# A change to a kernel

A Trainium2 kernel in Tile for eight cores. Each change is traced through the code before it is run; then its result is given, and at the end why.

## The inputs

From the reference program:

~~~python
kernel_name = 'mk_prb_d1_jaxref_r8_e9d5bd'
_drawn_inputs = setup_float32
def setup_float32(seed: int=0):
    np.random.seed(seed)
    _w = jnp.asarray
    def _L0_attn_setup():
        import jax, jax.numpy as jnp
        import numpy as np
        EMB, KDIM, B, S = (128, 64, 8, 256)
        key = jax.random.key(0)
        kx, kq, kk, kv1, kv2 = jax.random.split(key, 5)
        def xavier(k, shape):
            fan_in, fan_out = shape
            lim = (6.0 / (fan_in + fan_out)) ** 0.5
            return jax.random.uniform(k, shape, jnp.float32, -lim, lim)
        return {'x': jax.random.normal(kx, (B, S, EMB), jnp.float32), 'w_q': xavier(kq, (EMB, KDIM)), 'w_k': xavier(kk, (EMB, KDIM)), 'w_v1': xavier(kv1, (EMB, KDIM)), 'w_v2': xavier(kv2, (KDIM, EMB))}
    _L0_attn_in = _L0_attn_setup()
    def _L0_ffn_setup():
        import jax, jax.numpy as jnp
        import numpy as np
        E = 16
        H = 128
        F = 256
        TOP_K = 1
        B, S = (2, 128)
        key = jax.random.key(0)
        ks = jax.random.split(key, 7)
        s = 0.02
        return {'hidden_states': jax.random.normal(ks[0], (B, S, H), jnp.float32), 'w_router': jax.random.normal(ks[1], (E, H), jnp.float32) * s, 'gate_up_proj': jax.random.normal(ks[2], (E, H, 2 * F), jnp.float32) * s, 'down_proj': jax.random.normal(ks[3], (E, F, H), jnp.float32) * s, 'w_gate': jax.random.normal(ks[4], (F, H), jnp.float32) * s, 'w_up': jax.random.normal(ks[5], (F, H), jnp.float32) * s, 'w_down': jax.random.normal(ks[6], (H, F), jnp.float32) * s}
    _L0_ffn_in = _L0_ffn_setup()
    _d = {'L0_attn_x': _L0_attn_in['x'], 'L0_attn_w_q': _L0_attn_in['w_q'], 'L0_attn_w_k': _L0_attn_in['w_k'], 'L0_attn_w_v1': _L0_attn_in['w_v1'], 'L0_attn_w_v2': _L0_attn_in['w_v2'], 'L0_ffn_w_router': _L0_ffn_in['w_router'], 'L0_ffn_gate_up_proj': _L0_ffn_in['gate_up_proj'], 'L0_ffn_down_proj': _L0_ffn_in['down_proj'], 'L0_ffn_w_gate': _L0_ffn_in['w_gate'], 'L0_ffn_w_up': _L0_ffn_in['w_up'], 'L0_ffn_w_down': _L0_ffn_in['w_down']}
    _x0 = _d['L0_attn_x']
    _d['L0_attn_x'] = jax.random.normal(jax.random.fold_in(jax.random.key(0), 1), (4, 1024, 128), dtype=_x0.dtype)
    del _x0
    return _d
def setup_float32(seed=0):
    import zlib
    import numpy as np
    out = dict(_drawn_inputs(seed))
    spreads = {}
    factors = {'L0_ffn_w_router': 8.0,
     'L0_ffn_gate_up_proj': 8.0,
     'L0_ffn_down_proj': 8.0,
     'L0_ffn_w_gate': 6.961,
     'L0_ffn_w_up': 6.905,
     'L0_ffn_w_down': 6.879}
    for name, (base, spread) in spreads.items():
        noise = np.random.default_rng([zlib.crc32(name.encode()), seed]).standard_normal(out[name].shape)
        drawn = base * np.exp(spread * noise) if base else spread * noise
        out[name] = jnp.asarray(drawn.astype(out[name].dtype))
    for name, factor in factors.items():
        out[name] = (out[name] * factor).astype(out[name].dtype)
    return out
def setup_inputs():
    return {k: jnp.asarray(v).astype(jnp.bfloat16) for k, v in setup_float32(0).items()}
~~~

## The kernel

This version passes the check below.

~~~python
import concourse.bass as bass
import concourse.tile as tile
from concourse import mybir
from concourse.libnrt import (
    PhysicalAddress,
    get_dma_mask_from_physical,
    logical_to_physical_core_id,
)
F32 = mybir.dt.float32
BF = mybir.dt.bfloat16
I16 = mybir.dt.int16
I32 = mybir.dt.int32
ACT = mybir.ActivationFunctionType
OP = mybir.AluOpType
AX = mybir.AxisListType
NEG = -1.0e30
EPS = 1e-5
MAGIC = 12582912.0
def input_shard_spec():
    return {"L0_attn_x": (("core_a", "core_b"), None, None)}
def kernel(tc, ins, outs):
    nc = tc.nc
    x = ins["L0_attn_x"]
    out = outs[0]
    import contextlib
    with contextlib.ExitStack() as st:
        cst = st.enter_context(tc.sbuf_pool(name="cst", bufs=1))
        wk = st.enter_context(tc.sbuf_pool(name="wk", bufs=1))
        ps = st.enter_context(tc.psum_pool(name="ps", bufs=4))
        ps2 = st.enter_context(tc.psum_pool(name="ps2", bufs=2))
        st.enter_context(
            tc.manual_schedule(
                engines={
                    mybir.EngineType.PE, mybir.EngineType.Activation, mybir.EngineType.DVE,
                    mybir.EngineType.SP, mybir.EngineType.Pool,
                }
            )
        )
        uid = [0]
        def bank(dtype=F32, shape=(128, 512)):
            uid[0] += 1
            return ps.tile(list(shape), dtype, name=f"bk{uid[0]}", tag="bk")
        def warm(dst, n):
            for _ in range(n):
                nc.tensor.matmul(dst, ones[:], ones[:], start=True, stop=True)
        def pair(dtype=F32, w=512):
            uid[0] += 1
            return ps2.tile([128, 2, w], dtype, name=f"pr{uid[0]}", tag="pr")
        def sb(name, shape, dtype=BF):
            return wk.tile(list(shape), dtype, name=name)
        xa = sb("xa", [128, 4, 2, 128])
        nc.sync.dma_start(out=xa[:], in_=x[0].rearrange("(j p two) e -> p j two e", two=2, p=128))
        wr = sb("wr", [16, 128])
        nc.scalar.dma_start(out=wr[:], in_=ins["L0_ffn_w_router"][:, :])
        nc.scalar.preload_act_table_set("natural_log_exp_and_others")
        wqkv = sb("wqkv", [128, 3, 64])
        nc.sync.dma_start(out=wqkv[:, 0, :], in_=ins["L0_attn_w_q"][:, :])
        nc.sync.dma_start(out=wqkv[:, 1, :], in_=ins["L0_attn_w_k"][:, :])
        nc.sync.dma_start(out=wqkv[:, 2, :], in_=ins["L0_attn_w_v1"][:, :])
        wv2 = sb("wv2", [64, 128])
        nc.sync.dma_start(out=wv2[:], in_=ins["L0_attn_w_v2"][:, :])
        wsh = sb("wsh", [128, 6, 128])
        nc.sync.dma_start(
            out=wsh[:, 0:2, :], in_=ins["L0_ffn_w_gate"].rearrange("(p c) h -> p c h", c=2)
        )
        nc.sync.dma_start(
            out=wsh[:, 2:4, :], in_=ins["L0_ffn_w_up"].rearrange("(p c) h -> p c h", c=2)
        )
        wdn = sb("wdn", [128, 256])
        nc.sync.dma_start(out=wdn[:], in_=ins["L0_ffn_w_down"][:, :])
        Wg = sb("Wg", [128, 16, 512])
        Wd = sb("Wd", [128, 16, 256])
        nc.sync.dma_start(
            out=Wg[:], in_=ins["L0_ffn_gate_up_proj"].rearrange("e h f -> h e f")
        )
        nc.sync.dma_start(
            out=Wd[:].rearrange("p e (c h) -> p e c h", c=2),
            in_=ins["L0_ffn_down_proj"].rearrange("e (p c) h -> p e c h", c=2),
        )
        gat = [wk.tile([128, 4, 2, 128], BF, name=f"gat{j}") for j in range(4)]
        for j in range(4):
            nc.vector.memset(gat[j][:], 0.0)
        hv = nc.vector.partition_id() % 2
        ha = nc.scalar.partition_id() % 2
        hp = nc.gpsimd.partition_id() % 2
        def mk(name, shape, dtype, fill):
            t = cst.tile(list(shape), dtype, name=name)
            nc.gpsimd.memset(t[:], fill)
            return t
        ones = mk("ones", [128, 128], BF, 1.0)
        idb = cst.tile([128, 128], BF, name="idb")
        nc.gpsimd.affine_select(idb[:], ones[:], [[-1, 128]], OP.is_equal, 0.0, base=0, channel_multiplier=1)
        cen = cst.tile([128, 128], BF, name="cen")
        nc.gpsimd.memset(cen[:], -1.0 / 128)
        nc.gpsimd.affine_select(cen[:], cen[:], [[-1, 128]], OP.not_equal, 127.0 / 128, base=0, channel_multiplier=1)
        one1 = mk("one1", [128, 1], F32, 1.0)
        rst = mk("rst", [128, 4, 16], F32, 1.0)
        nc.gpsimd.memset(rst[:, :, 0:1], 0.0)
        lt = cst.tile([128, 128], BF, name="lt")
        nc.gpsimd.affine_select(lt[:], ones[:], [[1, 128]], OP.is_gt, 0.0, base=0, channel_multiplier=-1)
        base8 = cst.tile([128, 4, 16], BF, name="base8")
        nc.gpsimd.iota(base8[:], [[0, 4], [8, 16]], base=0, channel_multiplier=0, allow_small_or_imprecise_dtypes=True)
        npc = cst.tile([128, 1], F32, name="npc")
        nc.gpsimd.iota(npc[0:64, :], [[0, 1]], base=0, channel_multiplier=-1, allow_small_or_imprecise_dtypes=True)
        nc.gpsimd.iota(npc[64:128, :], [[0, 1]], base=-1024, channel_multiplier=-1, allow_small_or_imprecise_dtypes=True)
        zer = mk("zer", [128, 128], BF, 0.0)
        mm = cst.tile([128, 2, 128], BF, name="mm")
        nc.gpsimd.affine_select(mm[:, 0, :], zer[:], [[-1, 128]], OP.is_gt, NEG, base=0, channel_multiplier=1)
        nc.gpsimd.affine_select(mm[:, 1, :], zer[:], [[-1, 128]], OP.is_ge, NEG, base=0, channel_multiplier=1)
        mo = cst.tile([128, 128], BF, name="mo")
        nc.gpsimd.tensor_copy(mo[:], mm[:, bass.ds(hp, 1), :].rearrange("p o k -> p (o k)"))
        vv = cst.tile([128, 8, 128], BF, name="vv")
        av = pair()
        wm = av[:, 1, 0:128]
        warm(wm, 15)
        t_wr = bank(BF, (128, 1024))
        nc.tensor.transpose(t_wr[:, 0:16], wr[:], idb[0:16, 0:16])
        xo = sb("xo", [128, 4, 128])
        xt = sb("xt", [128, 4, 128])
        nc.vector.tensor_copy(xo[:], xa[:, :, bass.ds(hv, 1), :].rearrange("p j o e -> p j (o e)"))
        nc.scalar.copy(xt[:], xa[:, :, bass.ds(1 - ha, 1), :].rearrange("p j o e -> p j (o e)"))
        srcs = (xo, xt)
        def two(name, shape, dtype=F32):
            return [sb(f"{name}{u}", shape, dtype) for u in range(2)]
        bs, dd, d2, m2, sv, var, lnv, rs, nmr = (
            two(n, [128, 4, 6] if n == "bs" else [128, 4])
            for n in ("bs", "dd", "d2", "m2", "sv", "var", "lnv", "rs", "nmr")
        )
        xs = two("xs", [128, 4, 128], BF)
        xn = xs[0]
        xnT = two("xnT", [128, 4, 128], BF)
        def bn(u, j):
            nc.vector.bn_stats(bs[u][:, j, :], srcs[u][:, j, :])
        def stat(u, k):
            b = bs[u]
            if k == 0:
                nc.vector.tensor_sub(dd[u][:], b[:, :, 1], b[:, :, 4])
                nc.vector.scalar_tensor_tensor(sv[u][:], b[:, :, 2], 128 * EPS, b[:, :, 5], OP.add, OP.add)
            elif k == 1:
                nc.vector.scalar_tensor_tensor(d2[u][:], dd[u][:], 0.25, dd[u][:], OP.mult, OP.mult)
            elif k == 2:
                nc.vector.scalar_tensor_tensor(var[u][:], sv[u][:], 1.0 / 128, d2[u][:], OP.mult, OP.add)
                if u == 0:
                    nc.vector.tensor_add(m2[u][:], b[:, :, 1], b[:, :, 4])
            else:
                nc.vector.scalar_tensor_tensor(nmr[u][:], m2[u][:], -0.5, rs[u][:], OP.mult, OP.mult)
        def rsq(u):
            nc.scalar.activation(lnv[u][:], var[u][:], ACT.Ln)
            nc.scalar.activation(rs[u][:], lnv[u][:], ACT.Exp, scale=-0.5)
        def scaled(eng, j):
            eng.tensor_scalar(xs[1][:, j, :], xt[:, j, :], rs[1][:, j : j + 1], None, OP.mult)
        def norm(eng, u, j):
            eng.tensor_scalar(
                xs[u][:, j, :], srcs[u][:, j, :], rs[u][:, j : j + 1], nmr[u][:, j : j + 1], OP.mult, OP.add
            )
        def transp(u, h):
            t_n = bank(BF, (128, 1024))
            for j in (2 * h, 2 * h + 1):
                nc.tensor.transpose(t_n[:, (j % 2) * 128 : (j % 2) * 128 + 128], xs[u][:, j, :], idb[:])
            return t_n
        def transp_out(u, h, t_n):
            nc.scalar.copy(xnT[u][:, 2 * h : 2 * h + 2, :], t_n[:, 0:256].rearrange("p (a b) -> p a b", a=2))
        bn(0, 0)
        bn(0, 1)
        wr0 = sb("wr0", [128, 16])
        nc.vector.tensor_copy(wr0[:], t_wr[:, 0:16])
        t_x = bank(BF, (128, 1024))
        for j in range(4):
            nc.tensor.transpose(t_x[:, j * 128 : (j + 1) * 128], xo[:, j, :], idb[:])
        xrT = sb("xrT", [128, 512])
        nc.scalar.copy(xrT[:], t_x[:, 0:512])
        wcp = bank()
        nc.tensor.matmul(wcp[:, 0:16], cen[:], wr0[:], start=True, stop=True)
        wrT = sb("wrT", [128, 32])
        warm(wm, 2)
        bn(0, 2)
        bn(0, 3)
        stat(0, 0)
        nc.vector.tensor_copy(wrT[:, 0:16], wcp[:, 0:16])
        stat(0, 1)
        nc.vector.tensor_sub(wrT[:, 16:32], wcp[:, 0:16], wrT[:, 0:16])
        stat(0, 2)
        rsq(0)
        iot = cst.tile([128, 16, 64], I16, name="iot")
        nc.gpsimd.iota(iot[:], [[1024, 16], [1, 64]], base=0, channel_multiplier=0)
        bn(1, 0)
        bn(1, 1)
        bn(1, 2)
        t_qkv = bank()
        for i in range(3):
            nc.tensor.matmul(
                t_qkv[0:64, i * 128 : (i + 1) * 128], wqkv[:, i, :], (cen if i else idb)[:], start=True, stop=True
            )
        wT = sb("wT", [64, 3, 128])
        nc.scalar.copy(wT[:], t_qkv[0:64, 0:384].rearrange("p (a b) -> p a b", a=3))
        stat(0, 3)
        for j in (3, 2):
            norm(nc.gpsimd, 0, j)
        bn(1, 3)
        norm(nc.vector, 0, 0)
        norm(nc.vector, 0, 1)
        lg = bank()
        for j in range(4):
            for i in range(2):
                nc.tensor.matmul(
                    lg[:, j * 16 : j * 16 + 16], xrT[:, j * 128 : (j + 1) * 128], wrT[:, 16 * i : 16 * i + 16],
                    start=(i == 0), stop=(i == 1),
                )
        l = lg[:, 0:64].rearrange("p (j e) -> p j e", j=4)
        t_s = pair(BF, 1024)
        for i in range(4):
            nc.tensor.transpose(t_s[:, 0, i * 128 : (i + 1) * 128], wsh[:, i, :], idb[:])
        wdv = wdn[:].rearrange("p (f c) -> p c f", c=2)
        for c in range(2):
            nc.tensor.transpose(t_s[:, 0, (4 + c) * 128 : (5 + c) * 128], wdv[:, c, :], idb[:])
        warm(wm, 2)
        nc.tensor.matmul(av[:, 0, 0:128], wT[:, 0, :], wT[:, 1, :], start=True, stop=True)
        nc.tensor.matmul(av[:, 0, 128:256], wT[:, 2, :], wv2[:], start=True, stop=True)
        wsT = sb("wsT", [128, 6, 128])
        nc.scalar.copy(wsT[:], t_s[:, 0, 0:768].rearrange("p (a b) -> p a b", a=6))
        wshT, wdT = wsT[:, 0:4, :], wsT[:, 4:6, :]
        A = sb("A", [128, 128])
        av2 = bank()
        wm = av2[:, 0:128]
        warm(wm, 4)
        Wv = sb("Wv", [128, 128])
        mx = sb("mx", [128, 4], F32)
        stat(1, 0)
        stat(1, 1)
        nc.vector.reduce_max(mx[:], l, axis=AX.X)
        stat(1, 2)
        onesf = mk("onesf", [128, 128], F32, 1.0)
        idf = cst.tile([128, 128], F32, name="idf")
        nc.gpsimd.affine_select(idf[:], onesf[:], [[-1, 128]], OP.is_equal, 0.0, base=0, channel_multiplier=1)
        io2 = cst.tile([128, 896], I16, name="io2")
        nc.gpsimd.iota(io2[:], [[1, 896]], base=0, channel_multiplier=0)
        npo = cst.tile([128, 7], F32, name="npo")
        nc.gpsimd.iota(npo[:], [[-128, 7]], base=0, channel_multiplier=-1, allow_small_or_imprecise_dtypes=True)
        xoT = xnT[0][:].rearrange("p a b -> p (a b)")
        oh0 = sb("oh0", [128, 4, 16], F32)
        cum = sb("cum", [128, 64], F32)
        oh = sb("oh", [128, 4, 16], BF)
        ohf = oh[:].rearrange("p j e -> p (j e)")
        sg = sb("sg", [128, 4], F32)
        sc = sb("sc", [128, 4], F32)
        nc.vector.tensor_tensor(oh0[:], l, mx[:].unsqueeze(2).broadcast_to([128, 4, 16]), OP.is_ge)
        nc.vector.tensor_mul(sg[:], mx[:], rs[0][:])
        nc.vector.tensor_tensor_scan(
            cum[:], rst[:].rearrange("p j e -> p (j e)"), oh0[:].rearrange("p j e -> p (j e)"), 0.0, OP.mult, OP.add
        )
        ta = transp(0, 0)
        transp_out(0, 0, ta)
        nc.scalar.activation(lnv[1][:], var[1][:], ACT.Ln)
        nc.scalar.mul(A[:], av[:, 0, 0:128], 0.125)
        nc.scalar.activation(rs[1][:], lnv[1][:], ACT.Exp, scale=-0.5)
        warm(wm, 2)
        tb = transp(0, 1)
        transp_out(0, 1, tb)
        nc.scalar.activation(sg[:], sg[:], ACT.Exp, scale=-1.0)
        nc.vector.scalar_tensor_tensor(
            ohf, cum[:], 1.0, oh0[:].rearrange("p j e -> p (j e)"), OP.is_equal, OP.mult
        )
        for j in range(2):
            scaled(nc.vector, j)
        warm(wm, 4)
        nc.vector.tensor_scalar(sg[:], sg[:], 1.0, None, OP.add)
        scaled(nc.vector, 2)
        nc.vector.reciprocal(sc[:], sg[:])
        qA = sb("qA", [128, 512])
        qh = [bank(), bank()]
        def query(h):
            nc.tensor.matmul(qh[h][:, 0:256], A[:], xoT[:, 256 * h : 256 * h + 256], start=True, stop=True)
        query(0)
        rk = bank()
        b8f = base8[:].rearrange("p j e -> p (j e)")
        nc.tensor.matmul(rk[:, 0:64], ones[:], b8f, start=True, stop=False)
        nc.tensor.matmul(rk[:, 0:64], lt[:], ohf, start=False, stop=False)
        for s_ in (1, 2, 3):
            nc.tensor.matmul(rk[:, 16 * s_ : 64], ones[:], ohf[:, 0 : 64 - 16 * s_], start=False, stop=False)
        for j in range(4):
            nc.tensor.matmul(rk[:, 64:80], ones[:], ohf[:, 16 * j : 16 * j + 16], start=False, stop=(j == 3))
        cmx = sb("cmx", [1, 1], I32)
        cnt = sb("cnt", [128, 16], F32)
        t4 = sb("t4", [128, 4, 16], F32)
        pos = sb("pos", [128, 4], F32)
        phl = sb("phl", [128, 2, 4])
        nc.vector.tensor_mul(t4[:], rk[:, 0:64].rearrange("p (j e) -> p j e", j=4), oh[:])
        scaled(nc.vector, 3)
        nc.vector.reduce_sum(pos[:], t4[:], axis=AX.X)
        query(1)
        ta = transp(1, 0)
        sp0 = pair()
        for q in range(2):
            nc.tensor.matmul(sp0[:, q, :], wshT[:, 2 * q, :], xoT, start=True, stop=True)
        tb = transp(1, 1)
        nc.scalar.copy(qA[:, 0:256], qh[0][:, 0:256])
        nc.scalar.copy(Wv[:], av[:, 0, 128:256])
        transp_out(1, 0, ta)
        nc.scalar.copy(qA[:, 256:512], qh[1][:, 0:256])
        transp_out(1, 1, tb)
        nc.scalar.copy(cnt[:], rk[:, 64:80])
        masks = (mm[:, 1, :], mo[:])
        nm = [sb(f"nm{j}", [128, 1], F32) for j in range(4)]
        rsum = [sb(f"rsum{j}", [128, 1], F32) for j in range(4)]
        ri = [sb(f"ri{j}", [128, 1], F32) for j in range(4)]
        Dr = [sb(f"Dr{j}", [128, 128]) for j in range(4)]
        Pq = [sb(f"Pq{j}", [128, 2, 128 * (j + 1)]) for j in range(4)]
        PA = [sb(f"PA{j}", [128, 2, 128 * (j + 1)]) for j in range(4)]
        P = [sb(f"P{j}", [128, 1024]) for j in range(4)]
        iof = iot[:].rearrange("p e s -> p (e s)")
        def mkP(eng, j, lo=0, hi=1024):
            eng.tensor_scalar(
                P[j][:, lo:hi], iof[:, lo:hi], pos[:, j : j + 1], sc[:, j : j + 1], OP.is_equal, OP.mult
            )
        def values(u):
            vp = bank()
            for i in range(4):
                nc.tensor.matmul(vp[:, i * 128 : (i + 1) * 128], xnT[u][:, i, :], Wv[:], start=True, stop=True)
            return vp
        def values_out(u, vp):
            nc.scalar.copy(vv[:, 4 * u : 4 * u + 4, :], vp[:].rearrange("p (a b) -> p a b", a=4))
        def in_pair():
            t = pair()
            return [t[:, 0, :], t[:, 1, :]]
        def score(j):
            n = 128 * (j + 1)
            one = j < 2
            sp = bank()[:, 0 : 2 * n].rearrange("p (u n) -> p u n", u=2) if one else pair()[:, :, 0:n]
            for u in range(2):
                nc.tensor.matmul(
                    sp[:, u, 0:n], qA[:, j * 128 : (j + 1) * 128],
                    xnT[u][:, 0 : j + 1, :].rearrange("p a b -> p (a b)"),
                    start=(u == 0 or not one), stop=False,
                )
                nc.tensor.matmul(
                    sp[:, u, n - 128 : n], idb[:], masks[u], start=False, stop=(u == 1 or not one)
                )
            return sp
        def row_max(j, sp):
            nc.vector.reduce_max(nm[j][:], sp, axis=AX.XY, negate=True)
        def prob(j, sp):
            nc.scalar.activation(Pq[j][:], sp, ACT.Exp, bias=nm[j][:], accum_out=rsum[j][:])
        def inv(j):
            nc.vector.reciprocal(ri[j][:], rsum[j][:])
        def diag(j):
            (nc.gpsimd if j in (1, 2) else nc.vector).tensor_scalar(Dr[j][:], idb[:], ri[j][:], None, OP.mult)
        def turn(j, dst):
            for u in range(2):
                for i in range(j + 1):
                    nc.tensor.matmul(
                        dst[:, u, i * 128 : (i + 1) * 128], Pq[j][:, u, i * 128 : (i + 1) * 128], Dr[j][:],
                        start=True, stop=True,
                    )
        def attend(j):
            for i in range(j + 1):
                for u in range(2):
                    nc.tensor.matmul(
                        acc[j], PA[j][:, u, i * 128 : (i + 1) * 128], vv[:, 4 * u + i, :], start=False, stop=False
                    )
        def shared(c, b_):
            for q in range(2):
                nc.tensor.matmul(b_[q], wshT[:, 2 * q + c, :], xoT, start=True, stop=True)
        sh = sb("sh", [128, 2, 512])
        nc.scalar.copy(sh[:], sp0[:])
        nc.gpsimd.tensor_copy(phl[:, 0, :], pos[:])
        nc.gpsimd.tensor_sub(phl[:, 1, :], pos[:], phl[:, 0, :])
        mkP(nc.gpsimd, 3, 0, 512)
        mkP(nc.gpsimd, 3, 512, 1024)
        mkP(nc.vector, 0)
        s0 = score(0)
        row_max(0, s0)
        prob(0, s0)
        s1 = score(1)
        row_max(1, s1)
        prob(1, s1)
        s2 = score(2)
        row_max(2, s2)
        vp = values(0)
        values_out(0, vp)
        s3 = score(3)
        row_max(3, s3)
        xg = sb("xg", [128, 1024])
        def gather(h_, j):
            nc.tensor.matmul(
                gp[h_][:], xn[:, j, :], P[j][:, 512 * h_ : 512 * h_ + 512], start=(j == 0), stop=(j == 2)
            )
        pr = bank()
        for j in range(4):
            for q in range(2):
                nc.tensor.matmul(
                    pr[:, j * 128 : (j + 1) * 128], phl[:, q, j : j + 1].broadcast_to([128, 128]), idb[:],
                    start=(q == 0), stop=(q == 1),
                )
        prob(2, s2)
        prob(3, s3)
        nc.scalar.preload_act_table_set("silu_and_others")
        for lo in (0, 512):
            for j in (1, 2):
                mkP(nc.vector, j, lo, lo + 512)
        gp = [bank(), bank()]
        gather(0, 0)
        for h_, j in ((1, 0), (0, 3), (0, 1), (0, 2), (1, 1), (1, 3), (1, 2)):
            gather(h_, j)
        prs = sb("prs", [128, 512], I16)
        PT = sb("PT", [128, 8, 512])
        def mkPT(eng, g):
            eng.tensor_scalar(PT[:, g, :], prs[:], 2048.0 * g, None, OP.is_equal)
        nc.vector.tensor_copy(xg[:, 0:512], gp[0][:])
        for j in range(4):
            inv(j)
        diag(1)
        diag(2)
        diag(0)
        nc.vector.tensor_copy(xg[:, 512:1024], gp[1][:])
        nc.vector.tensor_scalar(prs[:], pr[:], npc[:], None, OP.add)
        for g in (5, 6, 7):
            mkPT(nc.gpsimd, g)
        hsh = sb("hsh", [128, 2, 512])
        hA = sb("hA", [128, 2, 2, 512])
        sst = sb("sst", [128, 2, 512])
        def gate_up(h_, c, gu):
            for q in range(2):
                for e in range(8 * h_, 8 * h_ + 8):
                    nc.tensor.matmul(
                        gu[q][:, 64 * (e % 8) : 64 * (e % 8) + 64], Wg[:, e, 256 * q + c : 256 * q + 256 : 2],
                        xg[:, 64 * e : 64 * e + 64], start=True, stop=True,
                    )
            tmp = sb(f"ast{h_}{c}", [128, 512])
            nc.scalar.activation(tmp[:], gu[0], ACT.Silu)
            return tmp, gu[1]
        def glu(h_, c, t):
            nc.vector.tensor_mul(hA[:, c, h_, :], t[0][:], t[1])
        def shared_glu(c, t):
            nc.scalar.activation(sst[:, c, :], t[0], ACT.Silu)
            nc.vector.tensor_mul(hsh[:, c, :], sst[:, c, :], t[1])
        def turn_out(j, t):
            nc.scalar.copy(PA[j][:], t)
        g00 = gate_up(0, 0, in_pair())
        glu(0, 0, g00)
        g01 = gate_up(0, 1, in_pair())
        glu(0, 1, g01)
        g10 = gate_up(1, 0, [bank()[:], bank()[:]])
        t0 = bank()[:, 0:256].rearrange("p (u n) -> p u n", u=2)
        turn(0, t0)
        turn_out(0, t0)
        v1 = values(1)
        ya = bank()
        g11 = gate_up(1, 1, in_pair())
        glu(1, 0, g10)
        diag(3)
        nc.vector.reduce_max(cmx[:], cnt[0:1, :], axis=AX.X)
        glu(1, 1, g11)
        sh1 = in_pair()
        shared(1, sh1)
        nc.scalar.activation(sst[:, 0, :], sh[:, 0, :], ACT.Silu)
        nc.scalar.activation(sst[:, 1, :], sh1[0], ACT.Silu)
        nc.vector.tensor_mul(hsh[:, 0, :], sst[:, 0, :], sh[:, 1, :])
        nc.vector.tensor_mul(hsh[:, 1, :], sst[:, 1, :], sh1[1])
        for g in range(5):
            mkPT(nc.vector, g)
        fin = [sb(f"fin{j}", [128, 128]) for j in range(4)]
        y = sb("y", [128, 8, 128])
        def expert_down(g0, g1, ya):
            for g in range(g0, g1):
                for c in range(2):
                    for i in range(2):
                        e = 2 * g + i
                        nc.tensor.matmul(
                            ya[64 * i : 64 * i + 64, (g - g0) * 128 : (g - g0 + 1) * 128],
                            hA[:, c, e // 8, 64 * (e % 8) : 64 * (e % 8) + 64],
                            Wd[:, e, 128 * c : 128 * c + 128],
                            start=(c == 0), stop=(c == 1),
                        )
        acc = []
        def base(j, c):
            nc.tensor.matmul(
                acc[j], hsh[:, c, j * 128 : (j + 1) * 128], wdT[:, c, :], start=(c == 0), stop=False
            )
        def combine(j, lo, hi):
            for g in range(lo, hi):
                nc.tensor.matmul(
                    acc[j], PT[:, g, j * 128 : (j + 1) * 128], y[:, g, :], start=False, stop=(g == 7)
                )
        expert_down(0, 4, ya)
        nc.scalar.copy(y[:, 0:4, :], ya[:].rearrange("p (a b) -> p a b", b=128))
        values_out(1, v1)
        t1 = bank()[:].rearrange("p (u n) -> p u n", u=2)
        turn(1, t1)
        yb = pair()[:, 0, :]
        expert_down(4, 8, yb)
        for j in range(2):
            acc.append(bank()[:, 0:128])
            base(j, 0)
        t2 = pair()[:, :, 0:384]
        turn(2, t2)
        nc.scalar.copy(y[:, 4:8, :], yb.rearrange("p (a b) -> p a b", b=128))
        turn_out(1, t1)
        turn_out(2, t2)
        t3 = pair()
        for j in range(4):
            if j > 1:
                acc.append(bank()[:, 0:128])
                base(j, 0)
            base(j, 1)
            combine(j, 0, 4)
            if j == 0:
                turn(3, t3)
                turn_out(3, t3[:])
            attend(j)
            combine(j, 4, 8)
            nc.vector.tensor_add(fin[j][:], acc[j], xo[:, j, :])
        HOT = [mybir.EngineType.PE, mybir.EngineType.Activation, mybir.EngineType.Pool]
        cv = nc.values_load(
            cmx[0:1, 0:1], engines=HOT, min_val=0, max_val=512,
            skip_runtime_bounds_check_because="a count of at most 512 tokens",
        )
        with tc.If(cv > 64, preferred_fallthrough_block=False):
            G = nc.gpsimd
            tA = sb("tA", [128, 16], F32)
            o128 = sb("o128", [128, 16], F32)
            exc = sb("exc", [128, 17], F32)
            ex2 = sb("ex2", [128, 16], F32)
            be = sb("be", [128, 16], F32)
            Do = sb("Do", [128, 16], F32)
            nc.scalar.preload_act_table_set("natural_log_exp_and_others")
            G.memset(exc[:], 0.0)
            G.tensor_scalar(tA[:], cnt[:], 1.0 / 128, -65.0 / 128 - 0.49609375, OP.mult, OP.add)
            G.tensor_scalar(tA[:], tA[:], 0.0, MAGIC, OP.max, OP.add)
            G.tensor_scalar(tA[:], tA[:], MAGIC - 1.0, None, OP.subtract)
            G.tensor_scalar(o128[:], cnt[:], 64.5, 128.0, OP.is_ge, OP.mult)
            G.tensor_mul(o128[:], o128[:], tA[:])
            a, b = o128, ex2
            for d in (1, 2, 4, 8):
                G.tensor_copy(b[:, 0:d], a[:, 0:d])
                G.tensor_add(b[:, d:16], a[:, d:16], a[:, 0 : 16 - d])
                a, b = b, a
            G.tensor_copy(exc[:, 1:17], a[:])
            G.tensor_scalar(be[:], base8[:, 0, :], 128.0, None, OP.mult)
            G.tensor_sub(Do[:], exc[:, 0:16], be[:])
            t5 = sb("t5", [128, 4, 16], F32)
            t6 = sb("t6", [128, 4, 8], F32)
            sD = sb("sD", [128, 4], F32)
            sE = sb("sE", [128, 4], F32)
            po = sb("po", [128, 4], F32)
            mpo = sb("mpo", [128, 4], F32)
            msc = sb("msc", [128, 4], F32)
            def sum16(dst, src):
                G.tensor_add(t6[:], src[:, :, 0:8], src[:, :, 8:16])
                G.tensor_add(t6[:, :, 0:4], t6[:, :, 0:4], t6[:, :, 4:8])
                G.tensor_add(t6[:, :, 0:2], t6[:, :, 0:2], t6[:, :, 2:4])
                G.tensor_add(dst.unsqueeze(2), t6[:, :, 0:1], t6[:, :, 1:2])
            G.tensor_mul(t5[:], oh[:], be[:].unsqueeze(1).broadcast_to([128, 4, 16]))
            sum16(sE[:], t5)
            G.tensor_sub(sE[:], pos[:], sE[:])
            G.tensor_scalar(sE[:], sE[:], 63.5, None, OP.is_ge)
            G.tensor_mul(t5[:], oh[:], Do[:].unsqueeze(1).broadcast_to([128, 4, 16]))
            sum16(sD[:], t5)
            G.tensor_add(po[:], pos[:], sD[:])
            G.tensor_scalar(po[:], po[:], 63.0, None, OP.subtract)
            G.tensor_mul(po[:], po[:], sE[:])
            G.tensor_scalar(po[:], po[:], 1.0, None, OP.subtract)
            G.tensor_scalar(mpo[:], po[:], -1.0, None, OP.mult)
            so_ = sb("so_", [128, 4], F32)
            G.tensor_mul(so_[:], mx[:], rs[0][:])
            nc.scalar.activation(so_[:], so_[:], ACT.Exp, scale=-1.0)
            nc.scalar.activation(so_[:], so_[:], ACT.Ln, bias=one1[:])
            nc.scalar.activation(so_[:], so_[:], ACT.Exp, scale=-1.0)
            G.tensor_scalar(msc[:], so_[:], -1.0, None, OP.mult)
            lt16 = sb("lt16", [1, 7, 16], F32)
            eki = sb("eki", [1, 8], I32)
            for k in range(7):
                G.tensor_scalar(lt16[:, k, :], exc[0:1, 1:17], 128.0 * k, None, OP.is_le)
            for d in (8, 4, 2, 1):
                G.tensor_add(lt16[:, :, 0:d], lt16[:, :, 0:d], lt16[:, :, d : 2 * d])
            G.tensor_scalar(eki[:, 0:7].unsqueeze(2), lt16[:, :, 0:1], 15.0, None, OP.min)
            G.tensor_copy(eki[:, 7:8], exc[0:1, 16:17])
            pr = bank()
            for j in range(4):
                nc.tensor.matmul(
                    pr[:, j * 128 : (j + 1) * 128], po[:, j : j + 1].broadcast_to([128, 128]), idf[:],
                    start=True, stop=True,
                )
            pro = sb("pro", [128, 512], F32)
            nc.scalar.copy(pro[:], pr[:])
            def blocks(k0, k1):
                n = k1 - k0
                ab = sb(f"ab{k0}", [128, 896])
                Po = [sb(f"Po{k0}{j}", [128, 128 * n]) for j in range(4)]
                for j in range(4):
                    nc.scalar.activation(
                        ab[:, 0 : 128 * n], io2[:, 128 * k0 : 128 * k1], ACT.Abs, bias=mpo[:, j : j + 1]
                    )
                    nc.scalar.activation(
                        Po[j][:], ab[:, 0 : 128 * n], ACT.Relu, bias=so_[:, j : j + 1], scale=msc[:, j : j + 1]
                    )
                PTo = sb(f"PTo{k0}", [128, n, 512])
                for k in range(n):
                    nc.scalar.activation(ab[:, 0:512], pro[:], ACT.Abs, bias=npo[:, k0 + k : k0 + k + 1])
                    nc.scalar.activation(PTo[:, k, :], ab[:, 0:512], ACT.Relu, bias=one1[:], scale=-1.0)
                xgo = sb(f"xgo{k0}", [128, 128 * n])
                for lo in range(0, 128 * n, 512):
                    hi = min(lo + 512, 128 * n)
                    gp = bank()
                    for j in range(4):
                        nc.tensor.matmul(
                            gp[:, 0 : hi - lo], xn[:, j, :], Po[j][:, lo:hi], start=(j == 0), stop=(j == 3)
                        )
                    nc.scalar.copy(xgo[:, lo:hi], gp[:, 0 : hi - lo])
                yo = sb(f"yo{k0}", [128, n, 128])
                ho = sb(f"ho{k0}", [128, n, 2, 128])
                so = sb(f"so{k0}", [128, n, 2, 128], F32)
                uo = sb(f"uo{k0}", [128, n, 2, 128], F32)
                for k in range(n):
                    rv = nc.tensor.value_load(eki[0:1, k0 + k : k0 + k + 1], min_val=0, max_val=15)
                    we = Wg[:, bass.ds(rv, 1), :].rearrange("p o f -> p (o f)")
                    wde = Wd[:, bass.ds(rv, 1), :].rearrange("p o f -> p (o f)")
                    gu = bank()
                    for c in range(2):
                        for q in range(2):
                            nc.tensor.matmul(
                                gu[:, (2 * q + c) * 128 : (2 * q + c + 1) * 128],
                                we[:, 256 * q + c : 256 * q + 256 : 2],
                                xgo[:, 128 * k : 128 * k + 128], start=True, stop=True,
                            )
                    gu4 = gu[:].rearrange("p (q c s) -> p q c s", q=2, c=2)
                    nc.scalar.activation(so[:, k], gu4[:, 0], ACT.Silu)
                    nc.scalar.copy(uo[:, k], gu4[:, 1])
                    G.tensor_mul(ho[:, k], so[:, k], uo[:, k])
                    yk = bank()
                    for c in range(2):
                        nc.tensor.matmul(
                            yk[:, 0:128], ho[:, k, c, :], wde[:, 128 * c : 128 * c + 128],
                            start=(c == 0), stop=(c == 1),
                        )
                    nc.scalar.copy(yo[:, k, :], yk[:, 0:128])
                ad = sb(f"ad{k0}", [128, 4, 128], F32)
                for j in range(4):
                    ao = bank()
                    for k in range(n):
                        nc.tensor.matmul(
                            ao[:, 0:128], PTo[:, k, j * 128 : (j + 1) * 128], yo[:, k, :],
                            start=(k == 0), stop=(k == n - 1),
                        )
                    nc.scalar.copy(ad[:, j, :], ao[:, 0:128])
                for j in range(4):
                    G.tensor_add(fin[j][:], fin[j][:], ad[:, j, :])
            nc.scalar.preload_act_table_set("silu_and_others")
            blocks(0, 2)
            nb = nc.values_load(eki[0:1, 7:8], engines=HOT, min_val=0, max_val=896)
            with tc.If(nb > 256):
                blocks(2, 7)
        with tc.collective(replica_groups=[list(range(8))], shared_outs=[g_[:] for g_ in gat], sems=4) as cc:
            recv = cc.sems
            for arm in tc.SwitchCoreId([mybir.EngineType.Pool]):
                lg_ = arm.logical
                rank = lg_ % 8
                base = lg_ - rank
                n4 = arm.node_id_4
                pt = logical_to_physical_core_id(base, n4, trn_type="TRN2")
                def mask_to0(r):
                    src = logical_to_physical_core_id(base + r, n4, trn_type="TRN2")
                    return get_dma_mask_from_physical(src, pt)
                tgt = PhysicalAddress.from_phys(pt)
                m = mask_to0(rank)
                for j in range(4):
                    cc.remote_dma(
                        gat[j][:, rank // 2, rank % 2, :], fin[j][:],
                        remote_sem=recv[j], pid=tgt.pnc, routing_id=tgt.rid, dma_engine_mask=m,
                    )
                if rank == 0:
                    tot = sum(bin(mask_to0(r)).count("1") for r in range(8))
                    for j in range(4):
                        cc.wait_inc(recv[j], tot, acquire=[gat[j][:]])
        ov = out.rearrange("b (j p two) e -> p b j (two e)", two=2, p=128)
        for arm in tc.SwitchCoreId([mybir.EngineType.SP, mybir.EngineType.Activation]):
            if arm.logical % 8 == 0:
                for j in range(4):
                    (nc.scalar if j % 2 == 0 else nc.sync).dma_start(
                        out=ov[:, :, j], in_=gat[j][:].rearrange("p b t e -> p b (t e)")
                    )
~~~

## The check

Each version is built for the chip and then run in the instruction-level simulator with its race detector on. The run must end, and the outputs must be finite and agree with the reference within bounds. A version can fail by a data race, a semaphore race, a deadlock, NaN or inf, wrong values, a read of memory that it has not written, or a refusal by the build. The simulator fills memory that was never written with NaN and refuses most reads of bytes that still belong to an earlier tile. Tile gives a tile its slot at its first write; tiles of one tag take their slots in the order in which the code first writes them, while other ready work may be reordered; a deadlock over slots is found when the kernel is built.

## Change 1, to the kernel above

~~~diff
--- before.py
+++ after.py
@@ -343,7 +343,7 @@
         def inv(j):
             nc.vector.reciprocal(ri[j][:], rsum[j][:])
         def diag(j):
-            (nc.gpsimd if j in (1, 2) else nc.vector).tensor_scalar(Dr[j][:], idb[:], ri[j][:], None, OP.mult)
+            nc.vector.tensor_scalar(Dr[j][:], idb[:], ri[j][:], None, OP.mult)
         def turn(j, dst):
             for u in range(2):
                 for i in range(j + 1):
@@ -397,22 +397,21 @@
         for lo in (0, 512):
             for j in (1, 2):
                 mkP(nc.vector, j, lo, lo + 512)
+        prs = sb("prs", [128, 512], I16)
+        nc.gpsimd.tensor_scalar(prs[:], pr[:], npc[:], None, OP.add)
         gp = [bank(), bank()]
         gather(0, 0)
         for h_, j in ((1, 0), (0, 3), (0, 1), (0, 2), (1, 1), (1, 3), (1, 2)):
             gather(h_, j)
-        prs = sb("prs", [128, 512], I16)
         PT = sb("PT", [128, 8, 512])
         def mkPT(eng, g):
             eng.tensor_scalar(PT[:, g, :], prs[:], 2048.0 * g, None, OP.is_equal)
         nc.vector.tensor_copy(xg[:, 0:512], gp[0][:])
         for j in range(4):
             inv(j)
-        diag(1)
-        diag(2)
-        diag(0)
         nc.vector.tensor_copy(xg[:, 512:1024], gp[1][:])
-        nc.vector.tensor_scalar(prs[:], pr[:], npc[:], None, OP.add)
+        for j in range(3):
+            diag(j)
         for g in (5, 6, 7):
             mkPT(nc.gpsimd, g)
         hsh = sb("hsh", [128, 2, 512])
~~~

### Trace

1. The hunks, in order.
- `diag`: the engine for j = 1, 2 moves from `nc.gpsimd` to `nc.vector`. It touches `Dr[j]`, `idb` and `ri[j]`, all SBUF.
- `prs = sb("prs", [128, 512], I16)` moves above `gp = [bank(), bank()]`. Its writer becomes `nc.gpsimd.tensor_scalar(prs[:], pr[:], npc[:], None, OP.add)`.
- `diag(1)`, `diag(2)`, `diag(0)` before the second `xg` copy become `for j in range(3): diag(j)` after it. The vector `prs` line goes away.

2. Operands of the new `diag`. `Dr[j]` is bf16 [128, 128] in SBUF, `idb` is bf16 [128, 128] in SBUF, and `ri[j]` is a [128, 1] F32 pointer scalar. VectorE takes that form, and `diag(0)` already had it. All operands start at partition 0, so no quadrant differs. The operands are legal.

3. Order of `Dr`. `inv(j)` for j = 0..3 writes `ri[j]` on the vector engine before the new loop. `turn(0, t0)` reads `Dr[0]` much later, `turn(1, t1)` and `turn(2, t2)` later still, and `diag(3)` stays before `turn(3, t3)`. Each reader follows its writer in program text, and the dependencies are tracked through tile access history. Does the same-engine read of `ri[j]` right after `inv` need a wait? The skill's VectorE page says the drain does not make such a read safe, but here every semaphore comes from tile tracking, as for `reciprocal(ri)` before the old `diag(0)`. The reads of `ri` are therefore ordered.

4. Operands of the new `prs` line. Where does `pr` live? `pr = bank()`, and `bank` returns `ps.tile(list(shape), dtype, ..., tag="bk")` with `ps = tc.psum_pool(name="ps", bufs=4)`. So `pr[:]` is a [128, 512] F32 tile of one full PSUM bank, written by the matmuls
`pr[:, j * 128 : (j + 1) * 128], phl[:, q, j : j + 1].broadcast_to([128, 128]), idb[:]`.
The new instruction is issued on `nc.gpsimd` and takes `pr[:]` as its tensor input. The page "PSUM — Partial Sum Buffer" states that GpSimd has no read or write port into PSUM, and that a GpSimd op with a PSUM operand fails the back end's verifier.

5. Could `pr` be a different object at that line? The other `pr = bank()` stands inside the `tc.If` block, later in the text, and is PSUM too. No line between the matmuls and the new instruction rebinds `pr` or copies it to SBUF; `prs` is the copy being made. The helper `pair` uses names such as `pr{uid[0]}` only as tile names. The operand is PSUM.

6. Could the engine be redirected? The call is `nc.gpsimd.tensor_scalar`, not an engine-agnostic form, and the kernel runs under `tc.manual_schedule` with `mybir.EngineType.Pool` listed. The instruction stays on Pool. Other Pool instructions in the printed code take SBUF operands: `phl` from `pos`, `mkP` from `iof`, `pos`, `sc`, and `mkPT` from `prs`. In the overflow block, `pr` is first copied by `nc.scalar.copy(pro[:], pr[:])`, and `uo` is made by a scalar copy from `gu4` before `G.tensor_mul`. Nothing in the code gives Pool a path into PSUM.

7. Slots of tag "bk" with the moved read. Before the change `pr` was read after both `gp` banks had been written; now it is read before them. The live tiles around there are `pr`, `gp[0]`, `gp[1]` and at most one other, against `bufs=4`. An earlier release of `pr` eases the pressure, so no cycle over slots arises. `vp` is released by `values_out(0, vp)` on the scalar queue ahead of `prob(2, s2)`.

8. Pool queue order. The new line sits behind the two `mkP(nc.gpsimd, 3, ...)` calls. It waits on the `pr` matmuls, which need `phl`, written earlier on the same Pool queue. `npc` is written by the two `iota` calls at the top. No cycle forms. `mkPT(nc.gpsimd, g)` for g = 5, 6, 7 reads `prs` after its writer, and the vector calls for g = 0..4 read it across engines under tracked dependencies. The I16 values would be the same as before: position minus partition, with -1024 folded in for the upper half.

9. Weighing. Order, slots and values of the moved lines hold. The one fault is the Pool instruction whose input `pr[:]` is a PSUM bank. It depends on no schedule and is met while the kernel is built, before any simulated cycle. The forecast is that the build refuses this version over the GpSimd operand in PSUM.

Verdict before the run: the build refuses it (chance of passing: 2 in 100).

### Result

The version was refused by the build.

~~~text
ValueError: I-461 (InstTensorScalarPtr): ins[0], tensor 'bk22_444', is in PSUM, which the Pool engine (nc.gpsimd) cannot read or write, and the compiler refuses it. Issue this instruction on nc.vector or nc.scalar, or give it a tensor in SBUF
~~~

## Why change 1 failed

Another version passed the same check. Against the failing version:

~~~diff
--- before.py
+++ after.py
@@ -343,7 +343,7 @@
         def inv(j):
             nc.vector.reciprocal(ri[j][:], rsum[j][:])
         def diag(j):
-            nc.vector.tensor_scalar(Dr[j][:], idb[:], ri[j][:], None, OP.mult)
+            (nc.gpsimd if j in (1, 2) else nc.vector).tensor_scalar(Dr[j][:], idb[:], ri[j][:], None, OP.mult)
         def turn(j, dst):
             for u in range(2):
                 for i in range(j + 1):
@@ -397,23 +397,21 @@
         for lo in (0, 512):
             for j in (1, 2):
                 mkP(nc.vector, j, lo, lo + 512)
-        prs = sb("prs", [128, 512], I16)
-        nc.gpsimd.tensor_scalar(prs[:], pr[:], npc[:], None, OP.add)
         gp = [bank(), bank()]
         gather(0, 0)
         for h_, j in ((1, 0), (0, 3), (0, 1), (0, 2), (1, 1), (1, 3), (1, 2)):
             gather(h_, j)
+        prs = sb("prs", [128, 512], I16)
         PT = sb("PT", [128, 8, 512])
         def mkPT(eng, g):
             eng.tensor_scalar(PT[:, g, :], prs[:], 2048.0 * g, None, OP.is_equal)
         nc.vector.tensor_copy(xg[:, 0:512], gp[0][:])
         for j in range(4):
             inv(j)
+        diag(1)
+        diag(2)
+        diag(0)
         nc.vector.tensor_copy(xg[:, 512:1024], gp[1][:])
-        for j in range(3):
-            diag(j)
-        for g in (5, 6, 7):
-            mkPT(nc.gpsimd, g)
         hsh = sb("hsh", [128, 2, 512])
         hA = sb("hA", [128, 2, 2, 512])
         sst = sb("sst", [128, 2, 512])
@@ -442,6 +440,9 @@
         t0 = bank()[:, 0:256].rearrange("p (u n) -> p u n", u=2)
         turn(0, t0)
         turn_out(0, t0)
+        nc.scalar.activation(prs[:], pr[:], ACT.Identity, bias=npc[:])
+        for g in (6, 7):
+            mkPT(nc.gpsimd, g)
         v1 = values(1)
         ya = bank()
         g11 = gate_up(1, 1, in_pair())
@@ -455,7 +456,7 @@
         nc.scalar.activation(sst[:, 1, :], sh1[0], ACT.Silu)
         nc.vector.tensor_mul(hsh[:, 0, :], sst[:, 0, :], sh[:, 1, :])
         nc.vector.tensor_mul(hsh[:, 1, :], sst[:, 1, :], sh1[1])
-        for g in range(5):
+        for g in range(6):
             mkPT(nc.vector, g)
         fin = [sb(f"fin{j}", [128, 128]) for j in range(4)]
         y = sb("y", [128, 8, 128])
~~~

`pr = bank()` draws from `ps = tc.psum_pool(name="ps", bufs=4)` through `ps.tile(..., tag="bk")`, so `pr` is a full PSUM bank, filled by the `phl`/`idb` matmuls. Change 1 added `nc.gpsimd.tensor_scalar(prs[:], pr[:], npc[:], None, OP.add)`. Its first input is that bank, its scalar `npc` is SBUF, and its engine is named explicitly. The message says this: an `InstTensorScalarPtr` whose `ins[0]`, tensor 'bk22_444', is in PSUM, which Pool cannot read or write. The message does not name `pr`, but this is the only Pool instruction that the change gives a `bk` tile. The deciding rule comes from the message and also from the Trainium skill's page "PSUM — Partial Sum Buffer": GpSimd has no access to PSUM. No order or timing enters.

The original kernel read the same `pr[:]` with `nc.vector.tensor_scalar`, an engine that may read PSUM, and that protected it. The other version deletes the Pool line and evacuates the bank with `nc.scalar.activation(prs[:], pr[:], ACT.Identity, bias=npc[:])`. ScalarE reads PSUM, and Pool's `mkPT` then sees only `prs` in SBUF. This cures the fault. The shift of `mkPT` for g = 5 to the vector engine and the restored `diag` play no part in it.

On a chip. The build refuses this version, so no program exists and nothing reaches a chip.

The trace in hindsight. The forecast was right, and by the real cause. Step 4 decided it: it traced `pr` to `psum_pool` and set it against the named engine. Steps 5 and 6 closed the two ways out, a rebound name and a redirected engine. One gloss in step 8 is false as worded: for the upper half `npc[64:128, :]` starts at base -1024 and counts its partitions from 64, so `prs` there is the position minus 1024 minus (partition - 64), not minus the full partition number. Its claim that the values are the same as before still holds. The recounts hold: `mkPT` takes g = 5, 6, 7 on Pool and 0 to 4 on vector. The refusal settles only the operand. The slot, queue-order and value findings of steps 3, 7 and 8 were not run for this version. The trace named no second fault.

To carry over. When a change moves an elementwise instruction to `nc.gpsimd`, trace each tensor operand back to the pool that made it; one from a `psum_pool` is refused, however well ordered the read is.
